# A change to a kernel

A Trainium2 kernel in Tile for eight cores. Each change is traced through the code before it is run; then its result is given, and at the end why.

## The inputs

From the reference program:

~~~python
kernel_name = 'mk_early_fusion_d1_tok_img1024_r4_550f61'
~~~

The reference program's inputs, by name, type and shape, before any split over the cores:

~~~text
x: bfloat16 [16, 3, 256, 256]
txt: bfloat16 [16, 128, 256]
L0_tok_scharr: bfloat16 [2, 1, 3, 3]
L0_attn_qkv_w: bfloat16 [768, 256]
L0_attn_qkv_b: bfloat16 [768]
L0_attn_proj_w: bfloat16 [256, 256]
L0_attn_proj_b: bfloat16 [256]
L0_ffn_gate_w: bfloat16 [8, 256]
L0_ffn_gate_b: bfloat16 [8]
L0_ffn_w1: bfloat16 [8, 256, 352]
L0_ffn_b1: bfloat16 [8, 352]
L0_ffn_w3: bfloat16 [8, 256, 352]
L0_ffn_b3: bfloat16 [8, 352]
L0_ffn_w2: bfloat16 [8, 352, 256]
L0_ffn_b2: bfloat16 [8, 256]
L0_ffn_sw1: bfloat16 [256, 352]
L0_ffn_sb1: bfloat16 [352]
L0_ffn_sw3: bfloat16 [256, 352]
L0_ffn_sb3: bfloat16 [352]
L0_ffn_sw2: bfloat16 [352, 256]
L0_ffn_sb2: bfloat16 [256]
~~~

## The kernel

This version passes the check below.

~~~python
from contextlib import nullcontext
import math
import numpy as np
import ml_dtypes
import concourse.bass as bass
from concourse import mybir
from concourse.replica_groups import get_cc_xor_peer_info
from concourse.dve_ops import TENSOR_TENSOR_REDUCE
BF = mybir.dt.bfloat16
F32 = mybir.dt.float32
FR = mybir.dt.float32r
F16 = mybir.dt.float16
I32 = mybir.dt.int32
U16 = mybir.dt.uint16
U32 = mybir.dt.uint32
AF = mybir.ActivationFunctionType
OP = mybir.AluOpType
AX = mybir.AxisListType
SHARD = ("core_a", "core_b", "hbm")
E, D, H, HEADS = 8, 256, 352, 16
HT = [(0, 128), (128, 128), (224, 128)]
CAP = 384
SUM_RECIP_MIN, SUM_RECIP_MAX = 1e-30, 1e25
ENGINES = (mybir.EngineType.PE, mybir.EngineType.Activation, mybir.EngineType.DVE)
SCHEDULE = """
t0 t1 t0 wa f0 t1 f0 f0 f1 f0 f1 f0 f0 f1 wb f0 f1 f1 f1 f0 f0 f0 f1 f0 f1
f1 f0 f1 f0 f1 f0 f1 e0 e0 f1 e0 f1 e0 e0 e0 e0 e0 e0 e0 e0 e1 e1 e0 e1 e1 e1 e1 e1 e1 e1 e1 e1 e1
"""
PITCH = 392
ROUND16 = 1.5 * 2.0 ** 27
SLOPES = [(2.0 ** -0.5) ** k for k in range(1, 17)]
GRAY = (0.2989, 0.587, 0.114)
def input_shard_spec():
    return {"x": (SHARD, None, None, None), "txt": (SHARD, None, None)}
def _consts():
    bf = ml_dtypes.bfloat16
    p = np.arange(128)
    ident = np.eye(128, dtype=np.float32)
    eu = (p[None, :] == p[:, None] + 1).astype(np.float32)
    el = (p[None, :] == p[:, None] - 1).astype(np.float32)
    par = (p // 16) % 2
    before = (p[:, None] < p[None, :]).astype(np.float32)
    cb = np.concatenate([ident, eu, el, before, np.ones((128, 128))], axis=1).astype(bf)
    ch = np.concatenate([np.tile(p % 16, (128, 1)), np.tile(16 * np.arange(192), (128, 1))], axis=1).astype(np.float16)
    c = np.arange(192)
    rel = (p[:, None] - c[None, :]).astype(np.float32)
    ok = (rel <= 0) & (rel > -64)
    alibi = np.stack([np.where(ok, 4.0 * sl * rel, -1e30) for sl in SLOPES], axis=1).astype(bf)
    masks = np.stack([1.0 - par, par], axis=1).astype(np.float32)
    low = (p[:, None] % 16 == p[None, :] % 16).astype(np.float32)
    high = 1.0 * (p[:, None] // 16 == np.arange(8)[None, :])
    tok = (p[:, None] + 128 * np.arange(3)[None, :])
    base = np.tile(CAP * np.arange(8), (128, 1))
    iota8 = np.tile(np.arange(8), (128, 1))
    cf = np.concatenate([masks, ident, low, high, tok, base, iota8], axis=1).astype(np.float32)
    return cb, cf, ch, alibi.reshape(128, -1)
def kernel(tc, ins, outs):
    nc = tc.nc
    out = outs[0]
    cb_np, cf_np, ch_np, al_np = _consts()
    al_d = nc.inline_tensor(al_np, name="al")
    ch_d = nc.inline_tensor(ch_np, name="ch")
    cb_d = nc.inline_tensor(cb_np, name="cb")
    cf_d = nc.inline_tensor(cf_np, name="cf")
    with (
        tc.sbuf_pool(name="const", bufs=1) as cp,
        tc.sbuf_pool(name="work", bufs=2) as wp,
        tc.psum_pool(name="ps", bufs=6) as pp,
        tc.psum_pool(name="acc", bufs=1) as ap_,
    ):
        def ps(dtype=F32, cols=512):
            return pp.tile([128, cols], dtype, name="ps", tag="ps")
        half = cp.tile([128, 3], F32, name="half")
        nc.gpsimd.memset(half[:], -0.5)
        nc.scalar.preload_act_table_set("natural_log_exp_and_others")
        sc = cp.tile([128, 18], BF, name="sc")
        nc.scalar.dma_start(sc[:], ins["L0_tok_scharr"][:, :, :, :].rearrange("a b c d -> (a b c d)").partition_broadcast(128))
        cb = cp.tile([128, cb_np.shape[1]], BF, name="cbt")
        nc.scalar.dma_start(cb[:], cb_d[:, :])
        tokb = wp.tile([128, 7680], BF, name="tokb", tag="P1", bufs=1)
        xin = tokb[:, 0:3072].rearrange("p (b c n) -> p b c n", b=2, c=3)
        mats = tokb[:, 3072:7680].bitcast(FR).rearrange("p (a b n) -> p a b n", a=3, b=6)
        for b in range(2):
            nc.sync.dma_start(xin[:, b], ins["x"][b].rearrange("c (p t) w -> p c (t w)", t=2))
        cfull = cp.tile([128, cf_np.shape[1]], F32, name="cft")
        nc.scalar.dma_start(cfull[:], cf_d[:, :])
        ch = cp.tile([128, 320], F16, name="cht")
        nc.scalar.dma_start(ch[:], ch_d[:, :])
        txt = cp.tile([128, 2, 256], BF, name="txt")
        nc.sync.dma_start(txt[:], ins["txt"][:, :, :].rearrange("b p d -> p b d"))
        qkvw = cp.tile([128, 6, 256], BF, name="qkvw")
        nc.sync.dma_start(qkvw[:], ins["L0_attn_qkv_w"][:, :].rearrange("(o p) d -> p o d", p=128))
        W = cp.tile([128, HEADS, 192], BF, name="W")
        nc.sync.dma_start(W[:].rearrange("p h n -> p (h n)"), al_d[:, :])
        qkvb = cp.tile([6, 128], BF, name="qkvb")
        nc.sync.dma_start(qkvb[:], ins["L0_attn_qkv_b"][:].rearrange("(o p) -> o p", p=128))
        bvb = cp.tile([128, 256], BF, name="bvb")
        nc.sync.dma_start(bvb[:], ins["L0_attn_qkv_b"][512:768].partition_broadcast(128))
        projw = cp.tile([128, 2, 256], BF, name="projw")
        nc.sync.dma_start(projw[:], ins["L0_attn_proj_w"][:, :].rearrange("(o p) d -> p o d", p=128))
        pbb = cp.tile([128, 256], BF, name="pbb")
        nc.sync.dma_start(pbb[:], ins["L0_attn_proj_b"][:].partition_broadcast(128))
        gatew = cp.tile([8, 256], BF, name="gatew")
        nc.sync.dma_start(gatew[:], ins["L0_ffn_gate_w"][:, :])
        gbb = cp.tile([128, 8], BF, name="gbb")
        nc.sync.dma_start(gbb[:], ins["L0_ffn_gate_b"][:].partition_broadcast(128))
        bias = cp.tile([128, 352], BF, name="bias")
        nc.gpsimd.memset(bias[:], 0.0)
        nc.sync.dma_start(bias[0:8], ins["L0_ffn_b1"][:, :])
        nc.sync.dma_start(bias[8:16], ins["L0_ffn_b3"][:, :])
        nc.sync.dma_start(bias[16:17], ins["L0_ffn_sb1"][:].unsqueeze(0))
        nc.sync.dma_start(bias[17:18], ins["L0_ffn_sb3"][:].unsqueeze(0))
        b2a = cp.tile([9, 256], BF, name="b2a")
        nc.sync.dma_start(b2a[0:8], ins["L0_ffn_b2"][:, :])
        nc.sync.dma_start(b2a[8:9], ins["L0_ffn_sb2"][:].unsqueeze(0))
        w1 = cp.tile([128, 9, 2, 352], BF, name="w1")
        w3 = cp.tile([128, 9, 2, 352], BF, name="w3")
        w2 = cp.tile([128, 9, 3, 256], BF, name="w2")
        nc.sync.dma_start(w1[:, 8], ins["L0_ffn_sw1"][:, :].rearrange("(c p) h -> p c h", p=128))
        nc.sync.dma_start(w3[:, 8], ins["L0_ffn_sw3"][:, :].rearrange("(c p) h -> p c h", p=128))
        nc.sync.dma_start(w2[:, 8, 0:2], ins["L0_ffn_sw2"][0:256, :].rearrange("(c p) d -> p c d", p=128))
        nc.gpsimd.memset(w2[0:32, :, 2], 0.0)
        nc.sync.dma_start(w2[32:128, 8, 2], ins["L0_ffn_sw2"][256:352, :])
        for e0 in range(0, 8, 2):
            nc.sync.dma_start(w1[:, e0:e0 + 2], ins["L0_ffn_w1"][e0:e0 + 2].rearrange("e (c p) h -> p e c h", p=128))
            nc.sync.dma_start(w3[:, e0:e0 + 2], ins["L0_ffn_w3"][e0:e0 + 2].rearrange("e (c p) h -> p e c h", p=128))
            for e in (e0, e0 + 1):
                nc.sync.dma_start(w2[:, e, 0:2], ins["L0_ffn_w2"][e, 0:256].rearrange("(c p) d -> p c d", p=128))
            nc.sync.dma_start(w2[32:128, e0:e0 + 2, 2], ins["L0_ffn_w2"][e0:e0 + 2, 256:352].rearrange("e p d -> p e d"))
        ident, eu, el = cb[:, 0:128], cb[:, 128:256], cb[:, 256:384]
        before, ones = cb[:, 384:512], cb[:, 512:640]
        iota16, iotahi = ch[:, 0:128], ch[:, 128:320]
        cf = cfull[:]
        low, high, tok = cf[:, 130:258], cf[:, 258:266], cf[:, 266:269]
        base8, iota8 = cf[:, 269:277], cf[:, 277:285]
        msk, identf = cf[:, 0:2], cf[:, 2:130]
        s3 = cp.tile([128, 2, 3, 3], BF, name="s3")
        nc.vector.tensor_scalar(s3[:].rearrange("p a b c -> p (a b c)"), sc[:], 0.5, None, OP.mult)
        tmpm = wp.tile([128, 2, 6, 128], F32, name="tmpm", tag="P0", bufs=1)
        def bm(eng, dst, m, i):
            eng.tensor_tensor(
                dst.rearrange("p (a b) m -> p a b m", a=2),
                m.unsqueeze(1).unsqueeze(1).broadcast_to([128, 2, 3, 128]),
                s3[:, :, i, :].unsqueeze(3).broadcast_to([128, 2, 3, 128]),
                OP.mult)
        bm(nc.vector, mats[:, 0], ident, 1)
        bm(nc.vector, mats[:, 1], ident, 2)
        bm(nc.gpsimd, tmpm[:, 0], eu, 0)
        bm(nc.vector, mats[:, 2], ident, 0)
        bm(nc.gpsimd, tmpm[:, 1], el, 2)
        nc.vector.tensor_tensor(mats[:, 1], mats[:, 1], tmpm[:, 0], OP.add)
        nc.vector.tensor_tensor(mats[:, 2], mats[:, 2], tmpm[:, 1], OP.add)
        wT = cp.tile([128, 2, 768], BF, name="wT")
        pT = cp.tile([128, 2, 256], BF, name="pT")
        gT = cp.tile([128, 2, 8], FR, name="gT")
        qb = cp.tile([128, 6], F32, name="qb")
        bT = cp.tile([128, 3, 18], F32, name="bT")
        gray = cp.tile([128, 2, 2, 258], FR, name="gray")
        nc.gpsimd.memset(gray[:, :, :, 0:1].bitcast(F32), 0.0)
        nc.gpsimd.memset(gray[:, :, :, 257:258].bitcast(F32), 0.0)
        hres = cp.tile([128, 2, 3, 256], F32, name="hres")
        def tokenize(b):
            g0 = wp.tile([128, 512], F32, name="g0", bufs=1)
            nc.scalar.mul(g0[:], xin[:, b, 0], GRAY[0])
            g1 = wp.tile([128, 512], F32, name="g1", bufs=1)
            nc.vector.scalar_tensor_tensor(g1[:], xin[:, b, 1], GRAY[1], g0[:], OP.mult, OP.add)
            nc.vector.scalar_tensor_tensor(
                gray[:, b, :, 1:257], xin[:, b, 2].rearrange("p (t w) -> p t w", t=2), GRAY[2],
                g1[:].rearrange("p (t w) -> p t w", t=2), OP.mult, OP.add)
            yield
            for po in range(2):
                cv = ps()
                first = True
                for c in range(2):
                    for pi in range(2):
                        kind = 0 if pi == po else (1 if po == 0 else 2)
                        for dj in range(3):
                            nc.tensor.matmul(cv[:, c * 256:(c + 1) * 256], mats[:, kind, c * 3 + dj],
                                             gray[:, b, pi, dj:dj + 256], start=first,
                                             stop=(pi == 1 and dj == 2), skip_group_check=True)
                            first = False
                nc.vector.tensor_reduce(hres[:, b, po], cv[:].rearrange("p (c w) -> p w c", c=2), AX.X, OP.add,
                                        apply_absolute_value=True)
            nc.gpsimd.tensor_copy(hres[:, b, 2], txt[:, b])
        def layernorm(src, dst, tag):
            st = wp.tile([128, 3, 6], F32, name="st" + tag, tag="st")
            mv = wp.tile([128, 3, 2], F32, name="mv" + tag, tag="mv")
            for t_ in range(3):
                nc.vector.bn_stats(st[:, t_], src[:, t_])
                nc.vector.bn_aggr(mv[:, t_], st[:, t_])
            rs = wp.tile([128, 3], F32, name="rs" + tag, tag="rs")
            nc.gpsimd.tensor_scalar(rs[:], mv[:, :, 1], 1e-5, None, OP.add)
            nc.gpsimd.tensor_tensor(rs[:], rs[:], half[:], OP.pow)
            for t_ in range(3):
                nc.vector.tensor_scalar(dst[:, t_], src[:, t_], mv[:, t_, 0:1], rs[:, t_:t_ + 1], OP.subtract, OP.mult)
        h2 = cp.tile([128, 2, 3, 256], F32, name="h2")
        xn2T = cp.tile([128, 2, 384, 2], BF, name="xn2T")
        rwT = cp.tile([9, 2, 384], BF, name="rwT")
        nc.vector.memset(rwT[:], 1.0)
        rwk = cp.tile([128, 2, 2, 3, 2], F32, name="rwk")
        idxA = cp.tile([128, 2, 192], U16, name="idxA")
        idxB = cp.tile([128, 2, 96], U16, name="idxB")
        cnt = cp.tile([1, 2, 8], I32, name="cnt")
        last_exp = None
        probs = [None, None]
        def front(b):
            nonlocal last_exp
            xn = wp.tile([128, 3, 256], BF, name="xn")
            layernorm(hres[:, b], xn, "a")
            hpb = hres[:, b]
            nc.gpsimd.tensor_tensor(hpb, hres[:, b], pbb[:].unsqueeze(1).broadcast_to([128, 3, 256]), OP.add)
            xnT = wp.tile([128, 2, 384], BF, name="xnT")
            for c in range(2):
                t = ps(BF, 1024)
                for k in range(3):
                    nc.tensor.transpose(t[:, k * 128:(k + 1) * 128], xn[:, k, c * 128:(c + 1) * 128], ident)
                nc.vector.tensor_copy(xnT[:, c, 0:256].rearrange("p (m o) -> p o m", o=2),
                                      t[:, 0:256].rearrange("p (o m) -> p o m", o=2))
                nc.scalar.copy(xnT[:, c, 256:384], t[:, 256:384])
            yield
            qT = wp.tile([128, 2, 384], BF, name="qT")
            kEO = wp.tile([128, 2, 2, 384], BF, name="kEO")
            va = wp.tile([128, 3, 16, 17], BF, name="va")
            for o in range(4):
                t = ps()
                for c in range(2):
                    nc.tensor.matmul(t[:, 0:384], wT[:, c, o * 128:(o + 1) * 128], xnT[:, c], start=(c == 0), stop=(c == 1))
                if o < 2:
                    nc.scalar.activation(qT[:, o], t[:, 0:384], AF.Identity, bias=qb[:, o:o + 1])
                else:
                    for e in range(2):
                        nc.vector.tensor_scalar(kEO[:, e, o - 2], t[:, 0:384], qb[:, o:o + 1], msk[:, e:e + 1], OP.add, OP.mult)
            nc.gpsimd.memset(va[:, :, :, 16:17], 1.0)
            for k in range(3):
                t = ps()
                for c in range(2):
                    nc.tensor.matmul(t[:, 0:256], xnT[:, c, k * 128:(k + 1) * 128], wT[:, c, 512:768], start=(c == 0), stop=(c == 1))
                nc.vector.tensor_tensor(va[:, k, :, 0:16], t[:, 0:256].rearrange("p (h d) -> p h d", h=16),
                                        bvb[:].rearrange("p (h d) -> p h d", h=16), OP.add)
            P = wp.tile([128, 16, 512], BF, name="P", tag="P%d" % b, bufs=1)
            probs[b] = P
            KT = [(0, 0, 192), (128, 192, 192), (256, 384, 128)]
            for e in range(2):
                for ct in range(2):
                    yield
                    ts = [ps() for g in range(4)]
                    for g in range(4):
                        h = ct * 8 + 2 * g + e
                        nc.tensor.matmul(ts[g][:, 0:384].rearrange("p (a n) -> p a n", a=2), ident,
                                         W[:, h].unsqueeze(1).broadcast_to([128, 2, 192]), start=True, stop=False, skip_group_check=True)
                        nc.tensor.matmul(ts[g][:, 384:512], ident, W[:, h, 0:128], start=False, stop=False, skip_group_check=True)
                    for k0, col, n in KT:
                        for g in range(4):
                            r = slice(32 * g, 32 * g + 32)
                            nc.tensor.matmul(ts[g][:, col:col + n], kEO[r, e, ct, k0:k0 + 128], qT[r, ct, k0:k0 + n],
                                             start=False, stop=(col == 384), skip_group_check=True)
                    for g in range(4):
                        h = ct * 8 + 2 * g + e
                        last_exp = nc.scalar.activation(P[:, h], ts[g][:], AF.Exp, scale=0.25)
            yield
            O = wp.tile([128, 6, 128], BF, name="O")
            ov = [ap_.tile([128, 512], F32, name="ov%d" % i, tag=("accA", "accB")[i]) for i in range(2)]
            def head_out(k, h, rows):
                bank = k if k < 2 else h // 8
                col = (h if k < 2 else 16 + h % 8) * 17
                return ov[bank][0:rows, col:col + 17]
            for k in range(3):
                for h in range(16):
                    nc.tensor.matmul(head_out(k, h, 128), P[:, h, KT[k][1]:KT[k][1] + 128], va[:, k, h],
                                     start=(h == 0 and k < 2), stop=(k == 0), skip_group_check=True)
            for k in range(1, 3):
                for h in range(16):
                    c0 = KT[k - 1][1] + 128
                    nc.tensor.matmul(head_out(k, h, 64), P[:, h, c0:c0 + 64], va[:, k - 1, h],
                                     start=False, stop=True, skip_group_check=True)
            rc = wp.tile([128, 2, 24], F32, name="rc")
            for i in range(2):
                o3 = ov[i][:, 0:408].rearrange("p (h d) -> p h d", h=24)
                nc.vector.reciprocal(rc[:, i], o3[:, :, 16])
                nc.vector.tensor_tensor(O[:, 3 * i:3 * i + 3].rearrange("p c (h d) -> p (c h) d", d=16), o3[:, :, 0:16],
                                        rc[:, i].unsqueeze(2).broadcast_to([128, 24, 16]), OP.mult)
            flag = in_range(rc)
            yield
            guard(flag, O, qT, kEO, va)
            yield
            OT = wp.tile([128, 2, 384], BF, name="OT")
            for c in range(2):
                t = ps(BF, 1024)
                for k in range(3):
                    nc.tensor.transpose(t[:, k * 128:(k + 1) * 128], O[:, ((0, 1), (3, 4), (2, 5))[k][c]], ident)
                nc.vector.tensor_copy(OT[:, c], t[:, 0:384])
            for k in range(3):
                t = ps()
                for c in range(2):
                    lt = OT[:, c, 256:384] if k == 2 else OT[:, c, 0:256].rearrange("p (m o) -> p o m", o=2)[:, k]
                    nc.tensor.matmul(t[:, 0:256], lt, pT[:, c], start=(c == 0), stop=(c == 1))
                nc.vector.tensor_tensor(h2[:, b, k], t[:, 0:256], hpb[:, k], OP.add)
            yield
            xn2 = wp.tile([128, 3, 256], F32, name="xn2", bufs=1)
            xn2R = wp.tile([128, 2, 384], FR, name="xn2R", bufs=1)
            layernorm(h2[:, b], xn2, "b")
            yield
            for c in range(2):
                t = ps()
                for k in range(3):
                    nc.tensor.transpose(t[:, k * 128:(k + 1) * 128], xn2[:, k, c * 128:(c + 1) * 128], identf)
                nc.vector.tensor_copy(xn2R[:, c], t[:, 0:384])
                nc.scalar.copy(xn2T[:, b, :, c], t[:, 0:384])
            yield
            t = ps()
            for k in range(3):
                for c in range(2):
                    nc.tensor.matmul(t[:, k * 8:k * 8 + 8], xn2R[:, c, k * 128:(k + 1) * 128], gT[:, c],
                                     start=(k == 0 and c == 0), stop=(c == 1), skip_group_check=True)
            lg = t[:, 0:24].rearrange("p (k e) -> p k e", k=3)
            mx = wp.tile([128, 3], F32, name="mx")
            nc.vector.tensor_reduce(mx[:], lg, AX.X, OP.max)
            sb = wp.tile([128, 3, 8], F32, name="sb")
            nc.vector.tensor_tensor(sb[:], lg, mx[:].unsqueeze(2).broadcast_to([128, 3, 8]), OP.subtract)
            last_exp = nc.scalar.activation(sb[:], sb[:], AF.Exp)
            sm = wp.tile([128, 3], F32, name="sm")
            nc.vector.tensor_reduce(sm[:], sb[:], AX.X, OP.add)
            nc.vector.reciprocal(sm[:], sm[:])
            nc.vector.tensor_tensor(sb[:], sb[:], sm[:].unsqueeze(2).broadcast_to([128, 3, 8]), OP.mult)
            bi = wp.tile([128, 3, 8], F32, name="bi")
            nc.vector.tensor_tensor(bi[:], sb[:], gbb[:].unsqueeze(1).broadcast_to([128, 3, 8]), OP.add)
            m8 = wp.tile([128, 3, 8], F32, name="m8")
            for k in range(3):
                nc.vector.max(m8[:, k], bi[:, k])
            mi = wp.tile([128, 3, 8], U32, name="mi")
            for k in range(3):
                nc.vector.max_index(mi[:, k], m8[:, k], bi[:, k])
            mf = wp.tile([128, 3, 2], F32, name="mf")
            nc.vector.tensor_copy(mf[:], mi[:, :, 0:2])
            oh = wp.tile([128, 2, 3, 8], F32, name="oh")
            nc.vector.tensor_tensor(oh[:], iota8.unsqueeze(1).unsqueeze(1).broadcast_to([128, 2, 3, 8]),
                                    mf[:].rearrange("p t k -> p k t").unsqueeze(3).broadcast_to([128, 2, 3, 8]), OP.is_equal)
            m = wp.tile([128, 3, 8], BF, name="m")
            nc.vector.tensor_tensor(m[:], oh[:, 0], oh[:, 1], OP.add)
            t = ps()
            for k in range(3):
                nc.tensor.matmul(t[:, k * 8:k * 8 + 8], before, m[:, k], start=(k == 0), stop=(k == 0), skip_group_check=True)
                for kk in range(k):
                    nc.tensor.matmul(t[:, k * 8:k * 8 + 8], ones, m[:, kk], start=False, stop=(kk == k - 1), skip_group_check=True)
            for k in range(3):
                nc.tensor.matmul(t[0:1, 24:32], ones[:, 0:1], m[:, k], start=False, stop=(k == 2), skip_group_check=True)
            nc.vector.tensor_scalar(cnt[:, b], t[0:1, 24:32], 1.0, None, OP.max)
            sl8 = wp.tile([128, 3, 8], F32, name="sl8")
            nc.vector.tensor_tensor(sl8[:], t[:, 0:24].rearrange("p (k e) -> p k e", k=3), base8.unsqueeze(1).broadcast_to([128, 3, 8]), OP.add)
            slw = wp.tile([128, 2, 3, 8], F32, name="slw")
            nc.vector.tensor_tensor(slw[:], oh[:], sl8[:].unsqueeze(1).broadcast_to([128, 2, 3, 8]), OP.mult)
            slot = wp.tile([128, 6], F32, name="slot")
            nc.vector.tensor_reduce(slot[:], slw[:].rearrange("p k t e -> p (k t) e"), AX.X, OP.add)
            lo = wp.tile([128, 6], F32, name="lo")
            yield
            hi = wp.tile([128, 6], F32, name="hi")
            nc.vector.tensor_scalar(hi[:], slot[:], -7.5, ROUND16, OP.add, OP.add)
            nc.vector.tensor_scalar(hi[:], hi[:], -ROUND16, None, OP.add)
            nc.vector.tensor_tensor(lo[:], slot[:], hi[:], OP.subtract)
            L = wp.tile([128, 6, 128], F16, name="L", tag="g0", bufs=1)
            R = wp.tile([128, 6, 192], F16, name="R", bufs=1)
            for q in range(6):
                (nc.gpsimd if q > 3 else nc.vector).tensor_scalar(L[:, q], iota16, lo[:, q:q + 1], None, OP.is_equal)
                nc.vector.tensor_scalar(R[:, q], iotahi, hi[:, q:q + 1], tok[:, q % 3:q % 3 + 1], OP.is_equal, OP.mult)
            yield
            t = ps()
            for q in range(6):
                nc.tensor.matmul(t[:, 0:192], L[:, q], R[:, q], start=(q == 0), stop=(q == 5))
            nc.vector.tensor_copy(idxA[:, b], t[:, 0:192])
            sl2 = wp.tile([128, 2, 6], F32, name="sl2")
            nc.vector.scalar_tensor_tensor(sl2[:, 0], slot[:], 4.0 * CAP, slot[:], OP.is_lt, OP.mult)
            nc.vector.tensor_scalar(sl2[:, 1], slot[:], -4.0 * CAP, 0.0, OP.add, OP.max)
            dB = wp.tile([128, 12, 8], F32, name="dB", bufs=1)
            nc.vector.tensor_tensor(dB[:], high.unsqueeze(1).broadcast_to([128, 12, 8]),
                                    sl2[:].rearrange("p a q -> p (a q)").unsqueeze(2).broadcast_to([128, 12, 8]), OP.mult)
            t = ps()
            nc.tensor.matmul(t[:, 0:96], low, dB[:].rearrange("p q n -> p (q n)"), start=True, stop=True)
            nc.scalar.copy(idxB[:, b], t[:, 0:96])
            rwo = wp.tile([128, 2, 3, 8], F32, name="rwo")
            nc.vector.tensor_tensor(rwo[:], oh[:], sb[:].unsqueeze(1).broadcast_to([128, 2, 3, 8]), OP.mult)
            nc.vector.tensor_reduce(rwk[:, b].rearrange("p k t g -> p (k t g)"), rwo[:].rearrange("p k t (g e) -> p (k t g) e", g=2), AX.X, OP.add)
            rw = wp.tile([128, 3, 8], BF, name="rw")
            nc.vector.tensor_tensor(rw[:], rwo[:, 0], rwo[:, 1], OP.add)
            t = ps(BF, 1024)
            for k in range(3):
                nc.tensor.transpose(t[0:8, k * 128:(k + 1) * 128], rw[:, k], ident)
            nc.vector.tensor_copy(rwT[0:8, b], t[0:8, 0:384])
        def in_range(rc):
            r = rc[:].rearrange("p a h -> p (a h)")
            ge = wp.tile([128, 48], F32, name="ge")
            nc.vector.tensor_scalar(ge[:], r, SUM_RECIP_MIN, None, OP.is_ge)
            ok = wp.tile([128, 48], BF, name="ok")
            nc.vector.scalar_tensor_tensor(ok[:], r, SUM_RECIP_MAX, ge[:], OP.is_le, OP.mult)
            t = ps()
            nc.tensor.matmul(t[0:1, 0:48], ones[:, 0:1], ok[:], start=True, stop=True)
            flag = wp.tile([1, 1], I32, name="flag")
            with nc.allow_low_precision("counts up to 6144 are exact"):
                nc.vector.tensor_reduce(flag[:], t[0:1, 0:48], AX.X, OP.add)
            return flag
        def guard(flag, O, qT, kEO, va):
            good = nc.values_load(flag[0:1, 0:1], min_val=0, max_val=48 * 128)
            with tc.If(good < 48 * 128):
                with tc.For_i(0, 2) as ct, tc.For_i(0, 8) as hm:
                    h = ct * 8 + hm
                    Wh = W[:, bass.ds(h, 1)].rearrange("p a n -> p (a n)")
                    qh = wp.tile([128, 384], BF, name="qh", bufs=1)
                    kf = wp.tile([128, 384], BF, name="kf", bufs=1)
                    nc.vector.tensor_scalar(qh[:], qT[:, bass.ds(ct, 1)].rearrange("p a n -> p (a n)"), high[:, bass.ds(hm, 1)], None, OP.mult)
                    nc.vector.tensor_tensor(kf[:], kEO[:, 0, bass.ds(ct, 1)].rearrange("p a n -> p (a n)"),
                                            kEO[:, 1, bass.ds(ct, 1)].rearrange("p a n -> p (a n)"), OP.add)
                    for k in range(3):
                        sc_ = ps()
                        lo_ = 128 if k == 0 else 0
                        nc.tensor.matmul(sc_[:, 128:256], Wh[:, 0:128], ident, start=True, stop=False, skip_group_check=True)
                        nc.tensor.matmul(sc_[:, 128:256], qh[:, k * 128:(k + 1) * 128], kf[:, k * 128:(k + 1) * 128],
                                         start=False, stop=True, skip_group_check=True)
                        st = wp.tile([128, 256], F32, name="st_", bufs=1)
                        if k > 0:
                            nc.tensor.matmul(sc_[0:64, 0:128], Wh[:, 128:192], ident, start=False, stop=False, skip_group_check=True)
                            nc.tensor.matmul(sc_[0:64, 0:128], qh[:, k * 128:k * 128 + 64], kf[:, (k - 1) * 128:k * 128],
                                             start=False, stop=True, skip_group_check=True)
                            nc.vector.memset(st[:, 0:128], -1e30)
                            nc.vector.tensor_copy(st[0:64, 0:128], sc_[0:64, 0:128])
                        nc.vector.tensor_copy(st[:, 128:256], sc_[:, 128:256])
                        mm = wp.tile([128, 2], F32, name="mm")
                        nc.vector.tensor_reduce(mm[:, 0:1], st[:, lo_:256], AX.X, OP.max)
                        nc.vector.tensor_scalar(mm[:, 0:1], mm[:, 0:1], -0.25, None, OP.mult)
                        pq = wp.tile([128, 2, 256], BF, name="pq", bufs=1)
                        nc.scalar.activation(pq[:, 0, lo_:256], st[:, lo_:256], AF.Exp, bias=mm[:, 0:1], scale=0.25)
                        tp = ps(BF, 1024)
                        for i in range(lo_ // 128, 2):
                            nc.tensor.transpose(tp[:, i * 128:(i + 1) * 128], pq[:, 0, i * 128:(i + 1) * 128], ident)
                        nc.vector.tensor_copy(pq[:, 1, lo_:256], tp[:, lo_:256])
                        ov = ps()
                        for i in range(lo_ // 128, 2):
                            nc.tensor.matmul(ov[:, 0:17], pq[:, 1, i * 128:(i + 1) * 128],
                                             va[:, k - 1 + i, bass.ds(h, 1)].rearrange("p a n -> p (a n)"),
                                             start=(i == lo_ // 128), stop=(i == 1))
                        nc.vector.reciprocal(mm[:, 1:2], ov[:, 16:17])
                        blk = ct * 3 + 2 if k == 2 else ct + 3 * k
                        nc.vector.tensor_scalar(O[:, bass.ds(blk, 1), bass.ds(hm * 16, 16)].rearrange("p a n -> p (a n)"),
                                                ov[:, 0:16], mm[:, 1:2], None, OP.mult)
        def weights_a():
            for c in range(2):
                t = ps(BF, 1024)
                for o in range(6):
                    nc.tensor.transpose(t[:, o * 128:(o + 1) * 128], qkvw[:, o, c * 128:(c + 1) * 128], ident)
                nc.scalar.copy(wT[:, c], t[:, 0:768])
            t = ps(BF, 1024)
            nc.tensor.transpose(t[:, 16:22], qkvb[:, :], ident[0:6, 0:6])
            nc.vector.tensor_copy(qb[:], t[:, 16:22])
        def weights_b():
            t = ps(BF, 1024)
            for c in range(2):
                for o in range(2):
                    nc.tensor.transpose(t[:, c * 256 + o * 128:c * 256 + (o + 1) * 128], projw[:, o, c * 128:(c + 1) * 128], ident)
            nc.scalar.copy(pT[:].rearrange("p c o -> p (c o)"), t[:, 0:512])
            t = ps(BF, 1024)
            for c in range(2):
                nc.tensor.transpose(t[:, c * 8:(c + 1) * 8], gatew[:, c * 128:(c + 1) * 128], ident[0:8, 0:8])
            for j, (o, n) in enumerate(HT):
                nc.tensor.transpose(t[0:n, 32 + 18 * j:50 + 18 * j], bias[0:18, o:o + n], ident[0:18, 0:18])
            nc.vector.tensor_copy(gT[:].rearrange("p c e -> p (c e)"), t[:, 0:16])
            nc.vector.tensor_copy(bT[:].rearrange("p c e -> p (c e)"), t[:, 32:86])
        def once(f):
            f()
            yield
        wa, wb = once(weights_a), once(weights_b)
        def step(g, n=1):
            for _ in range(n):
                next(g, None)
        every = cp.tile([128, 8, 2, 768], BF, name="every")
        mine = cp.tile([128, 2, 768], BF, name="mine")
        outv = out[:, :, :].rearrange("(r b) n d -> b r n d", b=2)
        def send(cc, b, sem):
            total = sum(bin(get_cc_xor_peer_info(q, q).peer_dma_mask).count("1") for q in range(8))
            for arm in tc.SwitchCoreId([mybir.EngineType.Pool, mybir.EngineType.SP], n=128):
                r = arm.logical % 8
                peer = get_cc_xor_peer_info(arm.logical, r)
                cc.remote_dma(every[:, r, b], mine[:, b], remote_sem=cc.sems[sem], pid=peer.peer_pid,
                              routing_id=peer.peer_routing_id, dma_engine_mask=peer.peer_dma_mask)
                if r == 0:
                    cc.wait_inc(cc.sems[sem], total, acquire=[every[:, :, b]])
                    nc.sync.dma_start(outv[b][:, 0:256].rearrange("r (p t) d -> p r (t d)", t=2), every[:, :, b, 0:512])
                    nc.sync.dma_start(outv[b][:, 256:384].rearrange("r p d -> p r d"), every[:, :, b, 512:768])
        first_silu = True
        with tc.collective(replica_groups=[list(range(8))], shared_outs=[every[:]], sems=2) as cc:
            regs = {}
            for eng, nm in ((nc.tensor, "pe"), (nc.scalar, "act"), (nc.vector, "dve")):
                regs[nm] = [eng.alloc_register("cnt_%s%d" % (nm, i)) for i in range(8)]
            def ffn(b):
                nonlocal first_silu
                accA = ap_.tile([128, 512], F32, name="accA", tag="accA")
                accB = ap_.tile([128, 512], F32, name="accB", tag="accB")
                acc = [accA[:, 0:256], accA[:, 256:512], accB[:, 0:256]]
                for k in range(3):
                    nc.tensor.matmul(acc[k], rwT[:, b, k * 128:(k + 1) * 128], b2a[:], start=(k != 1), stop=False, skip_group_check=True)
                us = []
                for j, (o, n) in enumerate(HT):
                    A1, A3 = ps(), ps()
                    for A, w in ((A3, w3), (A1, w1)):
                        for c in range(2):
                            nc.tensor.matmul(A[:, 0:384], w[:, 8, c, o:o + n], xn2T[:, b, :, c], start=(c == 0), stop=(c == 1))
                    u = wp.tile([128, 384], BF, name="us", bufs=3)
                    nc.scalar.activation(u[:], A3[:, 0:384], AF.Identity, bias=bT[:, j, 17:18])
                    nc.vector.scalar_tensor_tensor(u[:], A1[:, 0:384], bT[:, j, 16:17], u[:], OP.add, OP.mult)
                    us.append(u)
                yield
                for j, u in enumerate(us):
                    si = nc.scalar.activation(u[:], u[:], AF.Silu)
                    if first_silu:
                        first_silu = False
                        tc.add_manual_dep(si.ins, last_exp.ins.name, mybir.DependencyInfo(mybir.DependencyClass.NoSync, mybir.DependencyReason.DATA), reason="table order")
                    for k in range(3):
                        nc.tensor.matmul(acc[k], u[:, k * 128:(k + 1) * 128], w2[:, 8, j], start=False, stop=(j == 2), skip_group_check=True)
                for k in range(3):
                    nc.vector.tensor_tensor(h2[:, b, k], acc[k], h2[:, b, k], OP.add)
                yield
                shp = {}
                for eng, nm, pats in ((nc.tensor, "pe", (0, 1, 2)), (nc.scalar, "act", (1, 2, 3)), (nc.vector, "dve", (1, 2))):
                    rg = regs[nm]
                    eng.reg_load(rg, cnt[0:1, b])
                    vals = [eng.snap(r, min_val=1, max_val=CAP) for r in rg]
                    for pi, pat in enumerate(pats):
                        sh = [eng.shape_register(8 * pi + i) for i in range(8)]
                        for i in (0, 4):
                            eng.move_shape(sh[i:i + 4], [[(PITCH, 3), (1, v)] if pat == 3 else [(pat, v)] for v in vals[i:i + 4]])
                        shp[nm, pat] = sh
                oeT = probs[b][:].rearrange("p h n -> p (h n)")[:, 0:8 * CAP * 2].rearrange("p (e n c) -> p e n c", e=8, c=2)
                def up(e):
                    xg = wp.tile([128, CAP, 2], BF, name="xg", bufs=5)
                    nc.gpsimd.indirect_copy(xg[:].rearrange("p n c -> p (n c)").bitcast(F32), xn2T[:, b].rearrange("p n c -> p (n c)").bitcast(F32), idxA[:, b, e * 24:(e + 1) * 24], True)
                    pe0, pe1, pe2 = (shp["pe", i][e] for i in range(3))
                    ac1, ac2, ac3 = shp["act", 1][e], shp["act", 2][e], shp["act", 3][e]
                    dv1 = shp["dve", 1][e]
                    u1 = wp.tile([128, 3, PITCH], BF, name="u1", bufs=2)
                    u3 = wp.tile([128, 3, PITCH], BF, name="u3", bufs=2)
                    for j, (o, n) in enumerate(HT):
                        A1, A3 = ps(), ps()
                        for A, w, r in ((A3, w3, 8 + e), (A1, w1, e)):
                            nc.tensor.matmul(A[:, 0:CAP].shape_from_register(pe1), bias[:, o:o + n],
                                             ident[:, r:r + 1].broadcast_to([128, CAP]).shape_from_register(pe0), start=True, stop=False)
                            for c in range(2):
                                nc.tensor.matmul(A[:, 0:CAP].shape_from_register(pe1), w[:, e, c, o:o + n],
                                                 xg[:, :, c].shape_from_register(pe2), start=False, stop=(c == 1))
                        nc.scalar.activation(u3[:, j, 0:CAP].shape_from_register(ac1), A3[:, 0:CAP].shape_from_register(ac1), AF.Copy)
                        nc.vector.custom_op(TENSOR_TENSOR_REDUCE, out=u3[:, j, 0:CAP].shape_from_register(dv1), in0=A1[:, 0:CAP].shape_from_register(dv1),
                                            in1=u3[:, j, 0:CAP].shape_from_register(dv1), s1=1.0)
                    nc.scalar.activation(u1[:, :, 0:CAP].shape_from_register(ac3), u3[:, :, 0:CAP].shape_from_register(ac3), AF.Silu)
                    return u1
                def down(e, u1):
                    pe1 = shp["pe", 1][e]
                    ac1, ac2 = shp["act", 1][e], shp["act", 2][e]
                    dv1, dv2 = shp["dve", 1][e], shp["dve", 2][e]
                    for c in range(2):
                        Dn = ap_.tile([128, 512], F32, name="Dn", tag=("accA", "accB")[c])
                        for j in range(3):
                            nc.tensor.matmul(Dn[:, 0:CAP].shape_from_register(pe1), w2[:, e, j, c * 128:(c + 1) * 128],
                                             u1[:, j, 0:CAP].shape_from_register(pe1), start=(j == 0), stop=(j == 2))
                        if c == 0:
                            nc.scalar.activation(oeT[:, e, :, c].shape_from_register(ac2), Dn[:, 0:CAP].shape_from_register(ac1), AF.Copy)
                        else:
                            nc.vector.tensor_copy(oeT[:, e, :, c].shape_from_register(dv2), Dn[:, 0:CAP].shape_from_register(dv1))
                def combine(half):
                    cg = wp.tile([128, 2, 384, 2], BF, name="cg", tag="xn")
                    nc.gpsimd.indirect_copy(cg[:].rearrange("p q n c -> p (q n c)").bitcast(F32),
                                            oeT[:, 4 * half:4 * half + 4].rearrange("p e n c -> p (e n c)").bitcast(F32),
                                            idxB[:, b, 48 * half:48 * half + 48], True)
                    for q in range(2):
                        t = ps(BF, 1024)
                        for k in range(3):
                            for c in range(2):
                                nc.tensor.transpose(t[:, k * 256 + c * 128:k * 256 + (c + 1) * 128], cg[:, q, k * 128:(k + 1) * 128, c], ident)
                        for k in range(3):
                            dst = mine[:, b, k * 256:(k + 1) * 256] if half and q else h2[:, b, k]
                            nc.vector.scalar_tensor_tensor(dst, t[:, k * 256:(k + 1) * 256], rwk[:, b, q, k, half:half + 1], h2[:, b, k], OP.mult, OP.add)
                prev = None
                for e in range(8):
                    cur = up(e)
                    if prev is not None:
                        down(e - 1, prev)
                    if e == 6:
                        combine(0)
                    prev = cur
                    yield
                down(7, prev)
                yield
                combine(1)
                send(cc, b, b)
            t0, t1, f0, f1, e0, e1 = tokenize(0), tokenize(1), front(0), front(1), ffn(0), ffn(1)
            for g in SCHEDULE.split():
                with tc.high_priority() if g[2:] else nullcontext():
                    step({"t0": t0, "t1": t1, "f0": f0, "f1": f1, "e0": e0, "e1": e1, "wa": wa, "wb": wb}[g[:2]])
~~~

## The check

Each version is built for the chip and then run in the instruction-level simulator with its race detector on. The run must end, and the outputs must be finite and agree with the reference within bounds. A version can fail by a data race, a semaphore race, a deadlock, NaN or inf, wrong values, a read of memory that it has not written, or a refusal by the build. The simulator fills memory that was never written with NaN and refuses most reads of bytes that still belong to an earlier tile. Tile gives a tile its slot at its first write; tiles of one tag take their slots in the order in which the code first writes them, while other ready work may be reordered; a deadlock over slots is found when the kernel is built.

## Change 1, to the kernel above

~~~diff
--- before.py
+++ after.py
@@ -23,8 +23,8 @@
 SUM_RECIP_MIN, SUM_RECIP_MAX = 1e-30, 1e25
 ENGINES = (mybir.EngineType.PE, mybir.EngineType.Activation, mybir.EngineType.DVE)
 SCHEDULE = """
-t0 t1 t0 wa f0 t1 f0 f0 f1 f0 f1 f0 f0 f1 wb f0 f1 f1 f1 f0 f0 f0 f1 f0 f1
-f1 f0 f1 f0 f1 f0 f1 e0 e0 f1 e0 f1 e0 e0 e0 e0 e0 e0 e0 e0 e1 e1 e0 e1 e1 e1 e1 e1 e1 e1 e1 e1 e1
+t0 t1 t0 wa f0 t1 f0 f0 f1 f0 f1 f0 f0 f1 wb f0 f1 f0 f0 f0 f1 f0 f0 f1 f0 f1! f1! f1! f0 f1! f0 f1!
+e0 f1! e0 e0 f1! e0 f1! e0 f1! e0 e0 e0 e1 e1 e1 e0 e1 e0 e0 e1 e0 e1 e1 e1 e1 e1 e1 e1
 """
 PITCH = 392
 ROUND16 = 1.5 * 2.0 ** 27
@@ -279,6 +279,7 @@
                 nc.vector.reciprocal(rc[:, i], o3[:, :, 16])
                 nc.vector.tensor_tensor(O[:, 3 * i:3 * i + 3].rearrange("p c (h d) -> p (c h) d", d=16), o3[:, :, 0:16],
                                         rc[:, i].unsqueeze(2).broadcast_to([128, 24, 16]), OP.mult)
+            yield
             flag = in_range(rc)
             yield
             guard(flag, O, qT, kEO, va)
@@ -483,7 +484,7 @@
                     cc.wait_inc(cc.sems[sem], total, acquire=[every[:, :, b]])
                     nc.sync.dma_start(outv[b][:, 0:256].rearrange("r (p t) d -> p r (t d)", t=2), every[:, :, b, 0:512])
                     nc.sync.dma_start(outv[b][:, 256:384].rearrange("r p d -> p r d"), every[:, :, b, 512:768])
-        first_silu = True
+        first_silu = 0
         with tc.collective(replica_groups=[list(range(8))], shared_outs=[every[:]], sems=2) as cc:
             regs = {}
             for eng, nm in ((nc.tensor, "pe"), (nc.scalar, "act"), (nc.vector, "dve")):
@@ -508,8 +509,8 @@
                 yield
                 for j, u in enumerate(us):
                     si = nc.scalar.activation(u[:], u[:], AF.Silu)
-                    if first_silu:
-                        first_silu = False
+                    if first_silu < 3:
+                        first_silu += 1
                         tc.add_manual_dep(si.ins, last_exp.ins.name, mybir.DependencyInfo(mybir.DependencyClass.NoSync, mybir.DependencyReason.DATA), reason="table order")
                     for k in range(3):
                         nc.tensor.matmul(acc[k], u[:, k * 128:(k + 1) * 128], w2[:, 8, j], start=False, stop=(j == 2), skip_group_check=True)
~~~

### Trace

1. The diff, hunk by hunk.
 - `SCHEDULE` is rewritten: several `f1!` entries and a new interleave of `e0` with `e1`. It touches tags `accA`/`accB`, `u1`, `xg`, `ps`, and the numbered shape registers.
 - A `yield` is added in `front` before `flag = in_range(rc)`. It touches `rc`.
 - `first_silu` becomes an integer, starting at 0.
 - The manual dependency is added for three Silus instead of one.

2. Step counts. `front` had 13 yields, so 14 steps; it now has 15. The new schedule has 15 `f0` and 15 `f1`. `ffn` has 12 steps: shared part, Silu, `up(0)`..`up(7)`, `down(7)`, `combine(1)`. There are 12 `e0` and 12 `e1`, so every generator ends. `g[:2]` strips the `!`, and `g[2:]` selects `tc.high_priority()`.

3. The extra yield. Does `rc` or `ov` get lost across it? `rc` has two slots and is written once per batch, two tiles in all. Both reads of `ov` precede the yield. This is harmless.

4. Accumulators. `accA`/`accB` have one slot each. The `ov` of `f1` is written and read inside `f1` step 7, before the first `e0`. The `ffn(0)` accumulators live from `e0` 1 to `e0` 2; only `f1!` step 12 lies between, which uses `ps` alone. For `e1` 1 and 2 nothing lies between. No cycle arises here.

5. Inputs of `e0`. `f0` 15 precedes `e0` 1, so `rwT`, `idxA`, `idxB`, `rwk` and `cnt` for batch 0 are written. `f1` 15 comes after `e0` 5 and before `e1` 1. The single-slot tiles `xn2`, `xn2R`, `L`, `R` of `f0` are consumed before `f1` writes its own.

6. Silu dependency. At `e0` 2, `last_exp` is an already traced instruction, so the edge points backward. The gate Exp of `f1` (step 13) now comes after these Silus. That costs a table switch, while the Trainium skill's ScalarE page says the compiler back end places a load before every activation that needs one. Values stay intact.

7. Slots of `u1` (two). After `e0` 8, `up(5)` holds one slot. `e1` 3 runs `up(0)` and takes the other. `e0` 9 runs `up(6)`, whose `u1` needs the slot freed by `down(5)`, written later in the code. `down(5)` depends on its own `u1` and on `accA`/`accB`, not on the Silu of `up(6)`, so it can be issued first. No cycle follows. The same holds for `e1` 4 and `e0` 10.

8. Shape registers. Step 3 of each `ffn` runs `eng.reg_load(rg, cnt[0:1, b])`, then `sh = [eng.shape_register(8 * pi + i) for i in range(8)]` and `eng.move_shape(...)`. The numbers do not contain `b`: PE, ACT and DVE each use the same registers for both batches. Is batch 0 finished with them when batch 1 moves its counts in?
 - Old order: 11 `e0` steps, `e1 e1`, `e0` 12 (only `combine(1)` and `send`), then `e1` 3. Batch 0 was done with them.
 - New order: eight `e0` steps (the last is `up(5)` and `down(4)`), then `e1 e1 e1`. The third `e1` moves batch 1 counts. Then `e0` 9 runs `up(6)`, `down(5)`, `combine(0)`; `e0` 10 runs `up(7)`, `down(6)`; `e0` 11 runs `down(7)`.
 So batch 0 runs `down(5)`, `up(6)`, `down(6)`, `up(7)`, `down(7)` with batch 1 counts.

9. Consequence for expert 5. `up(5)` wrote `u1[:, :, 0:c0]` with the batch 0 count. `down(5)` reads `u1[:, j, 0:CAP].shape_from_register(pe1)` with batch 1 count c1. Example: c0 = 90 and c1 = 104 make PE read columns 90..103, never written under this tile; the slot holds an earlier `u1` there, or nothing. With eight cores having separate inputs, c1 > c0 on at least one is very likely.

10. Consequence elsewhere. Where c1 < c0, columns c1..c0-1 of `oeT` keep attention probabilities of tile `P`; `combine` gathers them and the result is finite and wrong. For experts 6 and 7, up and down use the same count, so only this second effect applies.

11. Weighing. The register overwrite is certain from program order. Its first effect is the `down(5)` read past the written columns of `u1`, met before any output comparison; wrong values are the runner-up. The slot and accumulator questions closed. The forecast is a refused read.

Verdict before the run: it reads memory that it has not written, or goes out of bounds (chance of passing: 4 in 100).

### Result

The version read memory that it had not written, or went out of bounds.

~~~text
concourse.bass_interp.WorkerFailure: Worker process crashed during simulation: 4 (exit code 1), 6 (exit code 1)
Worker 4 raised RuntimeError: Attempt to read data for sbuf tensor u1_1737 (id: 169) accessed memory that's potentially conflicting with
- u1_1513 (line 537, id: 150)
(The other workers' errors are in this exception's `raised`, and on stderr.)
~~~

## Trying a fix

Steps 8 and 9 found it: `u1_1737` is likely the `up(5)` tile, and `u1_1513`, from line 537, the slot's earlier one. Batch 1 counts may enter the shared shape registers only after batch 0's `down(7)`; moving the third `e1` supplies that without needing more registers.

~~~diff
--- before.py
+++ after.py
@@ -25,5 +25,5 @@
 SCHEDULE = """
 t0 t1 t0 wa f0 t1 f0 f0 f1 f0 f1 f0 f0 f1 wb f0 f1 f0 f0 f0 f1 f0 f0 f1 f0 f1! f1! f1! f0 f1! f0 f1!
-e0 f1! e0 e0 f1! e0 f1! e0 f1! e0 e0 e0 e1 e1 e1 e0 e1 e0 e0 e1 e0 e1 e1 e1 e1 e1 e1 e1
+e0 f1! e0 e0 f1! e0 f1! e0 f1! e0 e0 e0 e1 e1 e0 e0 e0 e1 e0 e1 e1 e1 e1 e1 e1 e1 e1 e1
 """
 PITCH = 392
~~~

Every `up` and `down` of batch 0 now precedes batch 1's `move_shape`; only `combine(1)` and `send` follow its first `up`, and they use no shape register. Both generators keep 12 steps. The two early `e1` steps stay adjacent, so no `Dn` falls between writing and reading their accumulators. The remaining risk is a fault in the high-priority `f1!` interleave that the crash hid; program order shows none. Chance of passing: 88 in 100.

The patched version was refused by the build.

~~~text
[INTERNAL_ERROR] [NCC_INLA001] Unhandled exception with message: === BIR verification failed ===
Reason: Instruction output is consumed by FP32r matmult I-218 but is not rounded to FP32r
Instruction: I-114
Opcode: DMACopy
Instruction Source: (DMACopy: I-114)Source Kernel "test_kernel:timed_kernel"File "kernel.py",line 84
~~~

### A second try, on top of the first

Change 1's message is gone; this version was refused by the build, so the simulator run was not reached. The new message names a DMACopy, I-114, at line 84: counted out, the `dma_start` into `xin`. Its bytes lie in `tokb`, beside `mats`, the FP32r weights of the convolution. `xin` takes elements 0 to 3071 and `mats` 3072 to 7679, so the bytes are disjoint; likely the verifier ties the plain bf16 copy to the FP32r reader through the shared tile, in the changed instruction order. A repair can part the two. Space is tight, so each image's `xin`, 3072 bytes per partition, takes one of the two slots of tag `xn`, which `cg` already makes that size; `mats` alone keeps `P1`, written only by the rounding Vector operations.

~~~diff
--- before.py
+++ after.py
@@ -78,9 +78,8 @@
         cb = cp.tile([128, cb_np.shape[1]], BF, name="cbt")
         nc.scalar.dma_start(cb[:], cb_d[:, :])
-        tokb = wp.tile([128, 7680], BF, name="tokb", tag="P1", bufs=1)
-        xin = tokb[:, 0:3072].rearrange("p (b c n) -> p b c n", b=2, c=3)
-        mats = tokb[:, 3072:7680].bitcast(FR).rearrange("p (a b n) -> p a b n", a=3, b=6)
+        xin = [wp.tile([128, 3, 512], BF, name="xin%d" % b, tag="xn") for b in range(2)]
+        mats = wp.tile([128, 3, 6, 128], FR, name="mats", tag="P1", bufs=1)
         for b in range(2):
-            nc.sync.dma_start(xin[:, b], ins["x"][b].rearrange("c (p t) w -> p c (t w)", t=2))
+            nc.sync.dma_start(xin[b][:], ins["x"][b].rearrange("c (p t) w -> p c (t w)", t=2))
         cfull = cp.tile([128, cf_np.shape[1]], F32, name="cft")
         nc.scalar.dma_start(cfull[:], cf_d[:, :])
@@ -162,9 +161,9 @@
         def tokenize(b):
             g0 = wp.tile([128, 512], F32, name="g0", bufs=1)
-            nc.scalar.mul(g0[:], xin[:, b, 0], GRAY[0])
+            nc.scalar.mul(g0[:], xin[b][:, 0], GRAY[0])
             g1 = wp.tile([128, 512], F32, name="g1", bufs=1)
-            nc.vector.scalar_tensor_tensor(g1[:], xin[:, b, 1], GRAY[1], g0[:], OP.mult, OP.add)
+            nc.vector.scalar_tensor_tensor(g1[:], xin[b][:, 1], GRAY[1], g0[:], OP.mult, OP.add)
             nc.vector.scalar_tensor_tensor(
-                gray[:, b, :, 1:257], xin[:, b, 2].rearrange("p (t w) -> p t w", t=2), GRAY[2],
+                gray[:, b, :, 1:257], xin[b][:, 2].rearrange("p (t w) -> p t w", t=2), GRAY[2],
                 g1[:].rearrange("p (t w) -> p t w", t=2), OP.mult, OP.add)
             yield
~~~

No DMA writes the tile that the convolution reads as FP32r any more. Slot sizes and counts stay the same: `mats` needs 9216 bytes of the 16384 in `P1`. Both `xin` tiles are last read in the first steps of `t0` and `t1`, before `f0` first writes `xn`, so no cycle over those slots arises. The risk is that the verifier's link is something other than the shared tile, or that a later refusal follows. Chance of passing: 69 in 100.

The patched version passed the check.

The run confirms that both refusals are gone; it does not show why the verifier linked I-114 to I-218, so the convolution as reader stays a guess (the patched version was not run on a chip). "`mats` alone keeps `P1`" is false: batch 1's `P` takes that tag later. The schedule patch cures the register fault and gives up batch 1's early `up(0)` and `up(1)` beside batch 0's last experts.

## Why change 1 failed

The rule comes from the code: a shape register's last user must precede the next `move_shape` to it, because `eng.shape_register(8 * pi + i)` carries no `b`. Before the change, the third `e1` stood after all twelve `e0` steps, so batch 0 had finished with the registers.

The second refusal has its rule in the build's text: what an FP32r matmul consumes of a DMACopy from a kernel input must have been rounded to FP32r by that copy. The kernel before the change passed with `xin` and `mats` in one tile, so sharing alone does not bring the refusal. Apart from the copy's place at line 84, the link is an inference; the runs show only that separate tiles remove it.

A chip would be harmed by the register fault too (not run). Where c1 < c0, the columns of experts 5 to 7 that batch 0 needs keep old probabilities in `oeT`, and `combine(1)` gathers them.

The trace in hindsight. The forecast was right. Step 8 decided it, by running the new order of `e0` and `e1` against shape registers that ignore `b`. Step 9 then gave the exact form of the message: an earlier `u1` in the same slot. The result bears out step 7 on the two `u1` slots, since the kernel reached the simulator. It also fits step 9's "very likely" guess on the counts, which the code does not print: worker 4 met such a read. Step 10's second effect, finite wrong values where c1 < c0, was not shown by this run; the patched version does not have it, because batch 0 has finished with the registers. The FP32r refusal, shown in the first try, was beyond what the trace looked at.

To carry over. When a schedule interleaves two instances of a generator, list the numbered registers they share and check that the last user in one instance comes before the other instance reloads them.
